# A change to a kernel

A Trainium2 kernel in raw Bass. Each change is traced through the code before it is run; then its result is given, and at the end why.

## The inputs

From the reference program:

~~~python
kernel_name = 'mk_metaformer_d1_conv_nhwc256_r2_0e5ce5'
~~~

The reference program's inputs, by name, type and shape:

~~~text
x: float32 [1, 192, 192, 128]
L0_conv_l_pair: float32 [1, 192, 192, 128]
L0_conv_protein_pair: float32 [1, 192, 192, 128]
L0_conv_inter_pair: float32 [1, 192, 192, 128]
L0_conv_z_mask: float32 [1, 192, 192]
L0_conv_ln_g: float32 [128]
L0_conv_ln_b: float32 [128]
L0_conv_lnc_g: float32 [64]
L0_conv_lnc_b: float32 [64]
L0_conv_Wg1: float32 [128, 64]
L0_conv_bg1: float32 [64]
L0_conv_Wg2: float32 [128, 64]
L0_conv_bg2: float32 [64]
L0_conv_Wg3: float32 [128, 64]
L0_conv_bg3: float32 [64]
L0_conv_W1: float32 [128, 64]
L0_conv_b1: float32 [64]
L0_conv_W2: float32 [128, 64]
L0_conv_b2: float32 [64]
L0_conv_W3: float32 [128, 64]
L0_conv_b3: float32 [64]
L0_conv_Wend: float32 [128, 128]
L0_conv_bend: float32 [128]
L0_conv_Wsum: float32 [64, 128]
L0_conv_bsum: float32 [128]
L0_ffn_Wr: float32 [128, 8]
L0_ffn_br: float32 [8]
L0_ffn_W1: float32 [8, 128, 256]
L0_ffn_b1: float32 [8, 256]
L0_ffn_W2: float32 [8, 256, 128]
L0_ffn_b2: float32 [8, 128]
L0_ffn_gamma: float32 [128]
L0_ffn_beta: float32 [128]
~~~

## The kernel

This version passes the check below. Parts that the changes do not touch are left out, as marked.

~~~python
from contextlib import ExitStack
import concourse.bass as bass
from concourse import mybir
F32 = mybir.dt.float32
F32R = mybir.dt.float32r
I32 = mybir.dt.int32
ALU = mybir.AluOpType
ACT = mybir.ActivationFunctionType
AX = mybir.AxisListType
P = 128
N = 192
CH = 128
# ... lines 13 to 15 left out
NBLK = N // BLOCK_A
# ... lines 17 to 22 left out
TOKENS = N * N
EXPERTS = 8
FF = 256
NCHUNK = 2 * FF // P
CAPACITY = -(-TOKENS * 5 // (4 * EXPERTS))
# ... lines 28 to 30 left out
CHUNKS = ((0, 8), (8, 16), (16, 24))
# ... lines 32 to 36 left out
class Chain:
    def __init__(self, eng, sem):
        self.eng, self.sem, self.count = eng, sem, 0
    def link(self, ins):
        self.count += 1
        ins.then_inc(self.sem, 1)
        self.eng.wait_ge(self.sem, self.count)
def load_tiles(eng, dst, src, n, sem, tiles=(0, TPB)):
# ... lines 45 to 69 left out
def ln_step(nc, dve, step, stepped, before, stats, work, channels, mulv, addv, rstd, shift, plus=0.0):
    v = nc.vector
    mean2, m2, diff, sq, var, t = (work[:, k, :] for k in range(6))
# ... lines 73 to 76 left out
        ins = v.tensor_tensor(work[:, 0:2, :].rearrange("p k w -> p w k"), stats[:, :, 1:3], stats[:, :, 4:6], ALU.add)
    elif step == 1:
        ins = v.tensor_tensor(diff, stats[:, :, 1], stats[:, :, 4], ALU.subtract)
    elif step == 2:
        ins = v.scalar_tensor_tensor(sq, diff, 0.25 * mulv, diff, ALU.mult, ALU.mult)
    elif step == 3:
        ins = v.scalar_tensor_tensor(var, m2, mulv / channels, sq, ALU.mult, ALU.add)
    elif step == 4:
        ins = v.tensor_scalar(var, var, addv, None, ALU.add)
    elif step < 5 + RSQRT_STEPS:
        ins = rsqrt_step(v, step - 5, y, t, var)
    else:
        ins = v.scalar_tensor_tensor(shift, mean2, -0.5, y, ALU.mult, ALU.mult)
# ... lines 90 to 97 left out
    mean2, m2, diff, sq, var, t = (part(work[:, q]) for q in range(6))
# ... lines 99 to 103 left out
        ins = v.tensor_tensor(work[:, 0:2, lo:hi, :].rearrange("p q k w -> p (k w) q"), of[:, :, 1:3], of[:, :, 4:6], ALU.add)
    elif step == 1:
        ins = v.tensor_tensor(diff, of[:, :, 1], of[:, :, 4], ALU.subtract)
    elif step == 2:
        ins = v.scalar_tensor_tensor(sq, diff, 0.25, diff, ALU.mult, ALU.mult)
# ... lines 109 to 112 left out
        ins = v.tensor_scalar(var, var, EPS5, None, ALU.add)
    elif step < 5 + RSQRT_STEPS:
        ins = rsqrt_step(v, step - 5, y, t, var)
    else:
        ins = v.scalar_tensor_tensor(shift, mean2, -0.5, y, ALU.mult, ALU.mult)
    ins.then_inc(stepped, 1)
def setup_parts(nc, d, s, ctx, ps):
    sb = lambda name, shape, dt=F32: ctx.enter_context(nc.sbuf_tensor(name, shape, dt))
    sem = lambda name: ctx.enter_context(nc.semaphore(name))
# ... lines 122 to 131 left out
    loaded, ident_made, const_made = sem("setup_loaded"), sem("ident_made"), sem("const_made")
    folds_made, folded, zm_turned, own = sem("folds_made"), sem("folded"), sem("zm_turned"), sem("setup_own")
# ... lines 134 to 145 left out
        half = slice(HID * h, HID * h + HID)
        more_loads += [(lnc_g[half, :], col(d["lnc_g"])), (lnc_b[half, :], col(d["lnc_b"])), (ws_raw[half, :], d["Wsum"])]
    n_loads = len(loads)
    def sync(sp):
        for dst, src in loads[0::2]:
            sp.dma_start(dst, src).then_inc(loaded, 16)
    def scalar(act):
        for dst, src in loads[1::2]:
            act.dma_start(dst, src).then_inc(loaded, 16)
    def gpsimd(pool):
        for dst, src in more_loads:
            pool.dma_start(dst, src).then_inc(more_loaded, 16)
        nc.gpsimd.memset(s["ident"][:], 0.0).then_inc(ident_made, 1)
        pool.wait_ge(ident_made, 1)
        nc.gpsimd.affine_select(out=s["ident"][:], in_=s["ident"][:], compare_op=ALU.not_equal, fill=1.0,
                                base=0, pattern=[[-1, P]], channel_multiplier=1).then_inc(ident_made, 1)
        nc.gpsimd.memset(s["ones"][:], 1.0).then_inc(const_made, 1)
        nc.gpsimd.memset(zeros[:], 0.0).then_inc(const_made, 1)
        nc.gpsimd.memset(s["ws2"][:], 0.0).then_inc(const_made, 1)
    def vector_first(dve):
        dve.wait_ge(const_made, 3)
        dve.wait_ge(loaded, 16 * n_loads)
        dve.wait_ge(more_loaded, 16 * len(more_loads))
        chain = Chain(dve, own)
        v = nc.vector
        chain.link(v.tensor_tensor(ln_b[:], ln_b[:], ln_g[:], ALU.subtract))
        chain.link(v.tensor_tensor(lnc_b[:], lnc_b[:], lnc_g[:], ALU.subtract))
        v.tensor_scalar(fold[:], zeros[:], ln_b[:, 0:1], 1.0 / CH, ALU.add, ALU.mult).then_inc(folds_made, 1)
        v.tensor_scalar(foldc[:], zeros[0:HID, :], lnc_b[0:HID, 0:1], 1.0 / HID, ALU.add, ALU.mult).then_inc(folds_made, 1)
        chain.link(v.tensor_scalar(bias_row[:, 0:512], bias_row[:, 0:512], 1.0 / CH, None, ALU.mult))
        v.tensor_scalar(bias_row[:, 512:640], bias_row[:, 512:640], 1.0 / HID, None, ALU.mult).then_inc(folds_made, 1)
# ... lines 177 to 196 left out
        ident = s["ident"]
        for bank, cols in ((2, slice(0, P)), (3, slice(P, N)), (4, slice(64, N))):
# ... lines 199 to 203 left out
        nc.tensor.matmul(ps[:, 0, :], s["ones"][0:1, :], bias_row[:, 0:512], start=False, stop=True).then_inc(folded, 1)
        nc.tensor.matmul(ps[:, 1, 0:CH], foldc[:], ws_raw[0:HID, :], start=True, stop=False)
        nc.tensor.matmul(ps[:, 1, 0:CH], s["ones"][0:1, :], bias_row[:, 512:640], start=False, stop=True).then_inc(folded, 1)
# ... lines 207 to 245 left out
def chain_step(nc, dve, step, stepped, before, stats, work, parts, rstd, shift, ready):
    v = nc.vector
    tiles = stats.shape[1]
    mean2, m2, diff, sq, var, t = (work[:, q, 0:tiles] for q in range(6))
# ... lines 250 to 253 left out
        ins = v.tensor_tensor(work[:, 0:2, 0:tiles].rearrange("p q w -> p w q"), stats[:, :, 1:3], stats[:, :, 4:6], ALU.add)
    elif step == 1:
        ins = v.tensor_tensor(diff, stats[:, :, 1], stats[:, :, 4], ALU.subtract)
    elif step == 2:
        ins = v.scalar_tensor_tensor(sq, diff, 0.25, diff, ALU.mult, ALU.mult)
    elif step == 3:
        ins = v.scalar_tensor_tensor(var, m2, 1.0 / CH, sq, ALU.mult, ALU.add)
# ... lines 261 to 264 left out
        ins = rsqrt_step(v, step - 5, y, t, var)
    elif step == LN_STEPS - 1:
        ins = v.scalar_tensor_tensor(shift, mean2, -0.5, y, ALU.mult, ALU.mult)
# ... lines 268 to 292 left out
def project_phase(nc, d, s):
    with ExitStack() as ctx:
        sb = lambda name, shape, dt=F32: ctx.enter_context(nc.sbuf_tensor(name, shape, dt))
        sem = lambda name: ctx.enter_context(nc.semaphore(name))
# ... lines 297 to 311 left out
        loaded = [[sem(f"loaded_{name}_{k}") for k in range(len(CHUNKS))] for name, _, _ in PASSES]
        statted = [sem("statted_early"), sem("statted_late")]
        coefs_ready, own, pool_passed = [sem("early_ready"), sem("late_ready")], sem("coef_stepped_a"), sem("pool_passed_a")
        q_made = sem("q_made")
        normed_act, normed_pool = sem("normed_act"), sem("normed_pool")
        turned, copied, projected = sem("turned"), sem("copied"), sem("projected")
# ... lines 318 to 322 left out
        block = ctx.enter_context(nc.Block())
# ... lines 324 to 340 left out
        def _(sp):
# ... lines 342 to 397 left out
        def norm(wait, engine_op, sem_out, n, G, which, last):
            if ahead(G, 3, last) is None:
                return
            count, (i, g, t0, size) = ahead(G, 3, last)
            if g == 0 or (i == 3 and t0 == IP_SPLIT):
                chain = chain_of(i, t0)[0]
                wait(coefs_ready[chain], n + count // NG_A + 1 + (chain == LATE and i == 3))
            for t in which(i, t0, size):
                ins = engine_op(tiles_in[i][:, t, :], coef_at(i, 0, t), coef_at(i, 1, t))
            ins.then_inc(sem_out, 1)
        @block.scalar
        def _(act):
            def op(x, r, b):
                return nc.scalar.activation(x, x, ACT.Identity, bias=b, scale=r)
            def copy_turned(n, count, grp):
                i, g, t0, size = grp
                act.wait_ge(turned, NG_A * n + count + 1)
                need(act, projected, NG_A * n + count - 1)
                if i == 0:
                    for k, (lo, _) in enumerate(CHUNKS):
                        if t0 == lo:
                            need(act, stored_xT[k], 16 * (n + count // NG_A))
                nc.scalar.copy(turned_x(count, i, t0, size), psT[:, count % 2, 0:size * P]).then_inc(copied, 1)
# ... lines 421 to 441 left out
        def _(pool):
# ... lines 443 to 474 left out
        def _(pe):
# ... lines 476 to 479 left out
            def turn(n, count, grp):
                i, g, t0, size = grp
                pe.wait_ge(normed_act, NG_A * n + count + 1)
                pe.wait_ge(normed_pool, NG_A * n + count + 1)
                need(pe, copied, NG_A * n + count - 1)
                for j in range(size):
                    ins = nc.tensor.transpose(psT[:, count % 2, j * P:j * P + P], tiles_in[i][:, t0 + j, :], s["ident"][:])
                ins.then_inc(turned, 1)
# ... lines 488 to 502 left out
        def _(dve):
            v = nc.vector
            chains = 0
            def stats_of(n, i, t):
# ... lines 507 to 509 left out
                chain, at = chain_of(i, t)
# ... lines 511 to 527 left out
            def body(n, last):
                for G, (i, g, t0, size) in enumerate(GROUPS_A):
# ... lines 530 to 533 left out
                    for k in range(max(len(coefs), len(tiles))):
                        if k < len(coefs):
                            chain, ahead_by, step = coefs[k]
# ... lines 537 to 576 left out
def mix_buffers(s):
    shared = s["shared"]
    X = 2 * TPB * CH
# ... lines 580 to 584 left out
def ffn_inputs(s):
    shared = s["shared"]
    X, H, B = 2 * TPB * CH, 8 * CH, TPB * CH
    return (shared[:, X + H:X + H + B].rearrange("p (t c) -> p t c", t=TPB),
            shared[:, X:X + H].rearrange("p (r t c) -> p r t c", r=2, t=4))
def triangle_phase(nc, d, s):
    with ExitStack() as ctx:
        sb = lambda name, shape, dt=F32: ctx.enter_context(nc.sbuf_tensor(name, shape, dt))
        sem = lambda name: ctx.enter_context(nc.semaphore(name))
# ... lines 594 to 604 left out
        loaded = s["operands_loaded"]
        turned, copied, summed, taken = sem("turned_b"), sem("copied_b"), sem("summed_b"), sem("taken_b")
        packed_act, packed_pool, packed_dve = sem("packed_act"), sem("packed_pool"), sem("packed_dve")
        block = ctx.enter_context(nc.Block())
# ... lines 609 to 621 left out
        def _(sp):
# ... lines 623 to 636 left out
        def _(pe):
            ident = s["ident"]
            def turn(Q):
                g, par, q = place(Q)
                if q == 0:
                    pe.wait_ge(loaded[par], 16 * N_LOADS * (g // 2 + 2 - par))
                need(pe, copied, Q - 1)
                wide, high = psT[:, Q % 2, 0, 0:2 * N], psT[:, Q % 2, 1, 0:2 * N]
                ends = lambda ap: ap.rearrange("p (e j) -> p e j", e=2)[:, :, P:N]
                for half, a in ((wide, 0), (high, P)):
                    for e in range(2):
                        nc.tensor.transpose(half[:, N * e:N * e + P], row(par, "ab1_low", a, 2 * q + e), ident[:])
                    ins = nc.tensor.transpose(ends(half), row(par, "ab1_high", a, 2 * q), ident[:])
                ins.then_inc(turned, 1)
# ... lines 651 to 672 left out
        def _(act):
            for Q in range(PAIRS_B):
                may_pack(act, Q)
                nc.scalar.copy(pp_now[:, Q % 2], pair_of(pp_low, Q)).then_inc(packed_act, 1)
                act.wait_ge(turned, Q + 1)
                nc.scalar.copy(ab1T[:, Q % 2].rearrange("p e j -> p (e j)"), psT[:, Q % 2, 0, 0:2 * N])
                nc.scalar.copy(sta_now[0:64, Q % 2].rearrange("p e j -> p (e j)"), psT[0:64, Q % 2, 1, 0:2 * N]).then_inc(copied, 1)
        @block.gpsimd
        def _(pool):
            for Q in range(PAIRS_B):
                may_pack(pool, Q)
                nc.gpsimd.tensor_copy(lp_now[:, Q % 2], pair_of(lp_low, Q))
                nc.gpsimd.tensor_copy(mov_now[:, Q % 2], pair_of(mov_high, Q)).then_inc(packed_pool, 1)
        @block.vector
        def _(dve):
# ... lines 688 to 692 left out
            def add(tiles, part):
# ... lines 694 to 702 left out
PAIRS = TPB // 2
CHUNK_OF = [k for k, (lo, hi) in enumerate(CHUNKS) for _ in range(lo, hi)]
def mix_phase(nc, d, s):
    with ExitStack() as ctx:
        sb = lambda name, shape, dt=F32: ctx.enter_context(nc.sbuf_tensor(name, shape, dt))
        sem = lambda name: ctx.enter_context(nc.semaphore(name))
# ... lines 709 to 711 left out
        coef_t, coef_2 = coefs[:, :, :, TRI_KIND, :], coefs[:, :, :, X2_KIND, :]
# ... lines 713 to 723 left out
        tri_normed_pool, turned, copied, projected, gated, tri_projected = (
# ... lines 725 to 729 left out
        y_made, x2_made, routed = sem("y_made"), sem("x2_made"), s["routed"]
        block = ctx.enter_context(nc.Block())
# ... lines 732 to 749 left out
        def to_measure(m, par, j):
            if isinstance(m, int) and (m, par) == (0, 0):
                block = (0, 1) if j < PAIRS // 2 else (1, 0)
# ... lines 753 to 755 left out
        def _(sp):
# ... lines 757 to 769 left out
            for par in range(2):
                for k in range(len(CHUNKS)):
                    sp.wait_ge(stored[par][k], 16 * NBLK // 2)
        def norm_tri(wait, op, sem_out, m, par, j, which):
# ... lines 774 to 776 left out
            if not isinstance(m, int) or PAIRS * n + j > 3:
                wait(turned, PAIRS * n + j - 3)
# ... lines 779 to 781 left out
        def _(act):
            def op(out, x, r, b):
                return nc.scalar.activation(out, x, ACT.Identity, bias=b, scale=r)
            def copy_turned(m, par, j):
                c = PAIRS * (2 * m + par) + j
                act.wait_ge(turned, c + 1)
                need(act, tri_projected, c - 1)
                nc.scalar.copy(triT[:, j % 2, :], psT[:, j % 2, 0:P]).then_inc(copied, 1)
# ... lines 790 to 805 left out
        def _(pool):
# ... lines 807 to 810 left out
            def slot(m, par, j):
# ... lines 812 to 816 left out
                pool.wait_ge(y_made, PAIRS * n + j + 1)
# ... lines 818 to 820 left out
                if not isinstance(m, int) or m > 0:
                    pool.wait_ge(routed, PAIRS * (n - 2) + j + 1)
                nc.gpsimd.tensor_tensor(x2[:, par, 2 * j:2 * j + 2, :], y[:, j % 2], x_in[:, par, 2 * j:2 * j + 2, :],
                                        ALU.add).then_inc(x2_made, 1)
# ... lines 825 to 828 left out
        def _(pe):
            w_end = s["w_all"][:, 6 * HID:6 * HID + CH]
            def turn(m, par, j):
                c = PAIRS * (2 * m + par) + j
                need(pe, copied, c - 1)
                pe.wait_ge(tri_normed_act, c + 1)
                pe.wait_ge(tri_normed_pool, c + 1)
                nc.tensor.transpose(psT[:, j % 2, 0:P], tri_n[:, j % 4].rearrange("p t c -> p (t c)"), s["ident"][:]
                                    ).then_inc(turned, 1)
            def slot(m, par, j):
# ... lines 839 to 860 left out
                if there(rm, rpar):
                    if pair == 0:
                        pe.wait_ge(coefs2_ready, 2 * rm + rpar + 1)
                    if pair % 2 == 1:
# ... lines 865 to 867 left out
                            ins = nc.tensor.matmul(s["psR"][32 * k:32 * k + 1, 0:CH], coef_2[:, rpar, 0, t:t + 1], x2[:, rpar, t, :],
                                                   start=False, stop=ends)
                        ins.then_inc(routed, 2)
            nc.tensor.matmul(s["psR"][:, 0:CH], s["ones"][0:HID, :], s["ws2"][0:HID, CH:2 * CH], start=True, stop=False)
# ... lines 872 to 874 left out
        def _(dve):
# ... lines 876 to 883 left out
            def coef_step(m, par, step):
# ... lines 885 to 896 left out
                elif step == LN_STEPS:
                    dve.wait_ge(stepped, before + LN_STEPS)
                    if tri_there:
                        v.tensor_scalar(now[:, 1, TRI_KIND, :], now[:, 1, TRI_KIND, :], 1.0, None, ALU.add).then_inc(shifted_t, 1)
                    if x2_there:
                        v.tensor_copy(s["coef_2"][:, :, bass.ds(TPB * (n - 2), TPB)], coef_2[:, par]).then_inc(coefs2_ready, 1)
# ... lines 903 to 906 left out
            def stats_x2(m, par, j):
                n = 2 * m + par
                dve.wait_ge(x2_made, PAIRS * n + j + 1)
# ... lines 910 to 940 left out
def load_x2(eng, d, s, n, k):
    lo, hi = CHUNKS[k]
    eng.dma_start(s["x2"][:, lo:hi, :].rearrange("p t c -> p (t c)"),
                  d["s_x2"][bass.ds(n, 1), :, lo * CH:hi * CH].rearrange("o p c -> (o p) c")).then_inc(s["x2_loaded"][k], 16)
def norm_x2(nc, s, n, g, i):
    t = 4 * g + i
    r, b = (s["coef_2"][:, q, bass.ds(TPB * n + t, 1)] for q in range(2))
# ... lines 948 to 1094 stand in the diff
            for lo, hi in (((0, 6),) if n < NBLK - 2 else ((0, 3), (3, 6)) if n < NBLK - 1 else ((0, 4), (4, 6)))]
CHAIN_D = {G: c for c, (first, end) in enumerate(CHAINS_D) for G in range(first, end)}
CHAIN_SPLIT = 7
STEPS_D = {}
for _c, (_first, _end) in enumerate(CHAINS_D):
    for _step in range(LN_STEPS):
        STEPS_D.setdefault(_end + 1 + (_step >= CHAIN_SPLIT and _end < SLOTS_D), []).append((_c, _step))
# ... lines 1102 to 1114 left out
U_RING = 4
def ffn_phase(nc, d, s):
    with ExitStack() as ctx:
        sb = lambda name, shape, dt=F32: ctx.enter_context(nc.sbuf_tensor(name, shape, dt))
        sem = lambda name: ctx.enter_context(nc.semaphore(name))
        G4 = 4 * CH
        x2 = s["x2"]
        x2b, vv, o_buf = sb("x2_beta", [P, 2, TPB, CH]), sb("ffn_sum", [P, 2, TPB, CH]), sb("out_buf", [P, TPB, CH])
        xh, xb, u = s["xh_d"], sb("xh_b2", [P, 3, 4, CH]), sb("u_d", [P, U_RING, 4, CH])
        xT_high, xT_low = sb("xT_high", [P, 2, G4], F32R), sb("xT_low", [P, 2, G4], F32R)
        hT = sb("hT", [P, 2, NCHUNK, G4])
# ... lines 1126 to 1132 stand in the diff
        xb_made, x2b_made, v_made, u_made, u_made_dve, u_made_pool, scaled, final = (
            sem(k) for k in ("xb_made", "x2b_made", "v_made", "u_made", "u_made_dve", "u_made_pool", "scaled", "final"))
        split = sem("split_d")
        statted, stepped = sem("statted_d"), sem("coef_stepped_d")
        block = ctx.enter_context(nc.Block())
# ... lines 1138 to 1143 left out
        def _(sp):
            def store(G):
                n, par, g = place(G)
                k = g // 2
                lo, hi = CHUNKS[k]
                sp.wait_ge(final, G + 1)
                if hi <= LOW:
                    sp.dma_start(d["out"][bass.ds(BLOCK_A * n + lo, hi - lo), 0:P, :].rearrange("a b c -> b a c"),
                                 o_buf[:, lo:hi, :]).then_inc(stored[k], 16)
                else:
# ... lines 1154 to 1159 stand in the diff
                    sp.wait_ge(x2b_made, S + 1)
                    load_x2(sp, d, s, S // NG + 1, S % NG // 2)
                for G in SCALED_IN.get(S - 1, []):
                    if G % 2 == 1:
                        store(G)
            for k in range(len(CHUNKS)):
                sp.wait_ge(stored[k], 16 * CHUNK_DMAS[k] * NBLK)
        def chain_done(eng, G):
            eng.wait_ge(stepped, LN_STEPS * (CHAIN_D[G] + 1))
# ... lines 1169 to 1174 left out
        @block.scalar
        def _(act):
            def op(out, x, r, b):
                return nc.scalar.activation(out, x, ACT.Identity, bias=b, scale=r)
            def copy_turned(G):
# ... lines 1180 to 1186 stand in the diff
                        act.wait_ge(raised, NCHUNK * S + f + 1)
# ... lines 1188 to 1194 stand in the diff
                    need(act, final, G - U_RING + 1)
                    scale_op(op, G, range(2) if G in HALVED_D else range(4), u_made)
        @block.tensor
        def _(pe):
            def turn(G):
                pe.wait_ge(normed, G + 1)
                need(pe, split, G - 1)
                for i in range(4):
                    ins = nc.tensor.transpose(psT[:, G % 2, i * P:i * P + P], xh[:, G % 2, i, :], s["ident"][:])
                ins.then_inc(turned, 1)
            def lower(G):
                pe.wait_ge(gelued, NCHUNK * (G + 1))
# ... lines 1207 to 1227 stand in the diff
        @block.gpsimd
        def _(pool):
            def op(out, x, r, b):
                return nc.gpsimd.tensor_scalar(out, x, r, b, ALU.mult, ALU.add)
            def spread(row):
                return row.unsqueeze(1).broadcast_to([P, 4, CH])
            def times_gamma(G):
# ... lines 1235 to 1242 left out
                nc.gpsimd.tensor_tensor(u[:, G % U_RING], u[:, G % U_RING], spread(s["gamma"][:]), ALU.mult).then_inc(scaled, 1)
            def add_rows(G):
# ... lines 1245 to 1247 left out
                need(pool, v_made, G - 2)
                nc.gpsimd.tensor_tensor(xb[:, G % 3], xh[:, G % 2], spread(s["b2"][:]), ALU.add).then_inc(xb_made, 1)
                if 4 * g == CHUNKS[k][0]:
                    pool.wait_ge(loaded[k], 16 * (n + 1))
# ... lines 1252 to 1257 stand in the diff
                    times_gamma(G)
                if S + 1 < SLOTS_D:
                    add_rows(S + 1)
        @block.vector
        def _(dve):
            v = nc.vector
            def norm(G, i):
                n, par, g = place(G)
                if i == 0:
                    k = CHUNK_OF[4 * g]
                    if 4 * g == CHUNKS[k][0]:
                        dve.wait_ge(loaded[k], 16 * (n + 1))
                    need(dve, turned, G - 1)
                    need(dve, xb_made, G - 1)
                norm_x2(nc, s, n, g, i)
            def split_low(G):
                dve.wait_ge(copied, G + 1)
                need(dve, raised, NCHUNK * (G - 1))
                v.tensor_tensor(xT_low[:, G % 2, :], psT[:, G % 2, :], xT_high[:, G % 2, :].bitcast(F32), ALU.subtract
                                ).then_inc(split, 1)
# ... lines 1278 to 1293 left out
                        coef[:, par, 0, tiles], coef[:, par, 1, tiles])
            def add_residual(G):
                n, par, g = place(G)
# ... lines 1297 to 1303 stand in the diff
                need(dve, final, G - U_RING + 1)
                scale_op(lambda out, x, r, b: v.tensor_scalar(out, x, r, b, ALU.mult, ALU.add), G, range(2, 4), u_made_dve)
            def finish(G):
                n, par, g = place(G)
                k = CHUNK_OF[4 * g]
                dve.wait_ge(scaled, G + 1)
                if 4 * g == CHUNKS[k][0]:
# ... lines 1311 to 1317 stand in the diff
                    if 2 <= S < SLOTS_D + 2:
                        stats_of(S - 2, i)
                for i in range(4):
                    if S + 2 < SLOTS_D:
# ... lines 1322 to 1328 stand in the diff
                        scale_late(G)
                for link in STEPS_D.get(S, []):
                    coef_step(*link)
                if S < SLOTS_D:
# ... lines 1333 to 1339 left out
def metaformer_kernel(nc, x, l_pair, protein_pair, inter_pair, z_mask, ln_g, ln_b, lnc_g, lnc_b, Wg1, bg1, Wg2, bg2,
                      Wg3, bg3, W1, b1, W2, b2, W3, b3, Wend, bend, Wsum, bsum, Wr, br, W1e, b1e, W2e, b2e, gamma, beta, out):
    grid = lambda ap: ap.rearrange("o a b c -> (o a) b c")
    d = dict(x=grid(x), lp=grid(l_pair), pp=grid(protein_pair), ip=grid(inter_pair), zm=z_mask.rearrange("o a b -> (o a) b"),
             ln_g=ln_g, ln_b=ln_b, lnc_g=lnc_g, lnc_b=lnc_b, Wg1=Wg1, bg1=bg1, Wg2=Wg2, bg2=bg2, Wg3=Wg3, bg3=bg3,
             W1=W1, b1=b1, W2=W2, b2=b2, W3=W3, b3=b3, Wend=Wend, bend=bend, Wsum=Wsum, bsum=bsum,
             Wr=Wr, br=br, W1e=W1e, b1e=b1e, W2e=W2e, b2e=b2e, gamma=gamma, beta=beta, out=grid(out))
# ... lines 1347 to 1352 left out
    with ExitStack() as ctx:
        s = {}
        for name, shape in (("ident", [P, P]), ("ones", [P, P]), ("w_all", [P, 6 * HID + CH]), ("ws2", [P, 2 * CH]),
                            ("mask", [P, NBLK * TPB]), ("coef_2", [P, 2, NBLK * TPB]),
                            ("w1", [P, 2 * FF]), ("w2", [P, NCHUNK, CH]), ("b1", [P, NCHUNK]), ("b2", [P, CH]),
                            ("gamma", [P, CH]), ("beta", [P, CH])):
# ... lines 1359 to 1361 left out
        s["x2_loaded"] = [ctx.enter_context(nc.semaphore(f"loaded_d_{k}")) for k in range(len(CHUNKS))]
        s["normed_d"], s["routed"] = (ctx.enter_context(nc.semaphore(k)) for k in ("normed_d", "routed"))
        chunk_sems = lambda name: [ctx.enter_context(nc.semaphore(f"{name}_{k}")) for k in range(len(CHUNKS))]
        s["loaded_x"] = [chunk_sems(f"loaded_xc{par}") for par in range(2)]
        s["loaded_xT"] = [chunk_sems(f"loaded_xT{par}") for par in range(2)]
        s["operands_loaded"] = [ctx.enter_context(nc.semaphore(f"loaded_{k}")) for k in ("even", "odd")]
        s["shared"] = ctx.enter_context(nc.sbuf_tensor("shared", [P, SPARE + len(PASSES) * TPB * CH], F32))
        s["operands"] = operand_views(s["shared"])
        s["x2"], s["xh_d"] = ffn_inputs(s)
        with nc.sbuf_tensor("tri", [P, NBLK * TPB, HID], F32) as tri:
# ... lines 1372 to 1381 stand in the diff
_FFN = ['Wr', 'br', 'W1', 'b1', 'W2', 'b2', 'gamma', 'beta']
_INS = ['x'] + ['L0_conv_' + n for n in _CONV] + ['L0_ffn_' + n for n in _FFN]
def kernel(**inputs):
# ... lines 1385 to 1398 left out
~~~

## The check

Each version is built for the chip and then run in the instruction-level simulator with its race detector on. The run must end, and the outputs must be finite and agree with the reference within bounds. A version can fail by a data race, a semaphore race, a deadlock, NaN or inf, wrong values, a read of memory that it has not written, or a refusal by the build. The simulator fills memory that was never written with NaN and refuses most reads of bytes that still belong to an earlier tile.

## Change 1, to the kernel above

~~~diff
--- before.py
+++ after.py
@@ -948,147 +948,168 @@
     ins = nc.vector.tensor_scalar(s["xh_d"][:, g % 2, i, :], s["x2"][:, t, :], r, b, ALU.mult, ALU.add)
     if i == 3:
         ins.then_inc(s["normed_d"], 1)
-def route_phase(nc, d, s):
-    with ExitStack() as ctx:
-        sb = lambda name, shape, dt=F32: ctx.enter_context(nc.sbuf_tensor(name, shape, dt))
-        sem = lambda name: ctx.enter_context(nc.semaphore(name))
-        E = EXPERTS
-        wr, br = sb("wr", [CH, E]), sb("br", [1, E])
-        shift_sum = sb("shift_sum", [P, 1])
-        mean, mean_col = sb("mean_rows", [P, CH]), sb("mean_col", [CH, 1])
-        vec = sb("router_rows", [1, 12, E])
-        scal = sb("router_scalars", [1, 16])
-        sq = sb("router_squares", [1, 3, E, E])
-        pick = sb("router_picks", [1, 2, E])
-        pick_v = sb("router_pick_v", [1, 2, E])
-        chosen, w_pair = sb("chosen", [1, 2], I32), sb("w_pair", [1, 2])
-        chosen_f, val = sb("chosen_f", [1, 2]), sb("chosen_val", [1, 2])
-        w_col = sb("w_col", [P, 2])
-        w2_raw, b2_raw = sb("w2_raw", [P, NCHUNK, CH]), sb("b2_raw", [1, 2, CH])
-        b2_row, b1_rows = sb("b2_row", [1, CH]), sb("b1_rows", [NCHUNK, P])
-        ps = ctx.enter_context(nc.psum_tensor("ps_route", [P, 4, 512], F32))
-        loaded, below_made, own, own_a = sem("route_loaded"), sem("below_made"), sem("dve_own_r"), sem("act_exp")
-        summed_shift, mean_made, turned, mean_kept, logits = (
-            sem(k) for k in ("summed_shift", "mean_made", "mean_turned", "mean_kept", "logits"))
-        max_made, probs_ready, gap_made, chosen_made, experts_loaded = (
-            sem(k) for k in ("max_made", "probs_ready", "gap_made", "chosen_made", "experts_loaded"))
-        weights_made, weights_spread, b1_turned, b2_made, b2_spread = (
-            sem(k) for k in ("weights_made", "weights_spread", "b1_turned", "b2_made", "b2_spread"))
-        block = ctx.enter_context(nc.Block())
-        affine_loaded = sem("affine_loaded")
-        below = sq[:, 2]
-        @block.gpsimd
-        def _(pool):
-            nc.gpsimd.memset(below, 1.0).then_inc(below_made, 1)
-            pool.wait_ge(below_made, 1)
-            nc.gpsimd.affine_select(out=below, in_=below, compare_op=ALU.is_gt, fill=0.0, base=0,
-                                    pattern=[[1, E], [-1, E]], channel_multiplier=0).then_inc(below_made, 1)
-        @block.sync
-        def _(sp):
-            sp.dma_start(wr[:], d["Wr"]).then_inc(loaded, 16)
-            sp.dma_start(br[:], d["br"].rearrange("(o e) -> o e", o=1)).then_inc(loaded, 16)
-            for k in range(len(CHUNKS)):
-                load_x2(sp, d, s, 0, k)
-            for k in ("gamma", "beta"):
-                sp.dma_start(s[k][:], d[k].rearrange("(o c) -> o c", o=1).broadcast_to([P, CH])).then_inc(affine_loaded, 16)
-            sp.wait_ge(chosen_made, 1)
-            for k in range(2):
-                e = sp.value_load(chosen[0:1, k:k + 1], min_val=0, max_val=E - 1)
-                at = bass.ds(e, 1)
-                half = slice(k * FF // P, (k + 1) * FF // P)
-                sp.dma_start(s["w1"][:, k * FF:(k + 1) * FF], d["W1e"][at].rearrange("o c f -> (o c) f")).then_inc(experts_loaded, 16)
-                sp.dma_start(w2_raw[:, half, :], d["W2e"][at].rearrange("o (c p) d -> p (o c) d", p=P)).then_inc(experts_loaded, 16)
-                sp.dma_start(b1_rows[half, :], d["b1e"][at].rearrange("o (c p) -> (o c) p", p=P)).then_inc(experts_loaded, 16)
-                sp.dma_start(b2_raw[0:1, k, :], d["b2e"][at]).then_inc(experts_loaded, 16)
-            sp.wait_ge(experts_loaded, 8 * 16)
-            sp.wait_ge(affine_loaded, 2 * 16)
-        @block.tensor
-        def _(pe):
-            ones = s["ones"]
-            pe.wait_ge(summed_shift, 1)
-            nc.tensor.matmul(ps[:, 0, 0:1], ones[:], shift_sum[:], start=True, stop=False)
-            pe.wait_ge(mean_made, 1)
-            nc.tensor.matmul(ps[:, 0, 0:1], mean[:], ones[:, 0:1], start=False, stop=True).then_inc(turned, 1)
-            pe.wait_ge(mean_kept, 1)
-            pe.wait_ge(loaded, 32)
-            nc.tensor.matmul(ps[0:1, 1, 0:E], mean_col[:], wr[:], start=True, stop=False)
-            nc.tensor.matmul(ps[0:1, 1, 0:E], ones[0:1, 0:1], br[:], start=False, stop=True).then_inc(logits, 1)
-            pe.wait_ge(weights_made, 1)
-            nc.tensor.matmul(ps[:, 2, 0:2], ones[0:1, :], w_pair[:], start=True, stop=True).then_inc(weights_spread, 1)
-            pe.wait_ge(experts_loaded, 8 * 16)
-            nc.tensor.transpose(ps[:, 0, 0:NCHUNK], b1_rows[:], s["ident"][0:NCHUNK, 0:NCHUNK]).then_inc(b1_turned, 1)
-            pe.wait_ge(b2_made, 1)
-            nc.tensor.matmul(ps[:, 3, 0:CH], ones[0:1, :], b2_row[:], start=True, stop=True).then_inc(b2_spread, 1)
-        @block.scalar
-        def _(act):
-            act.wait_ge(max_made, 1)
-            nc.scalar.activation(vec[:, 0], ps[0:1, 1, 0:E], ACT.Exp, bias=scal[:, 0:1], accum_out=scal[:, 1:2]).then_inc(own_a, 1)
-            act.wait_ge(probs_ready, 1)
-            nc.scalar.activation(vec[:, 3], vec[:, 2], ACT.Exp, bias=scal[:, 3:4], accum_out=scal[:, 4:5]).then_inc(own_a, 1)
-            act.wait_ge(gap_made, 1)
-            nc.scalar.activation(scal[:, 6:7], scal[:, 5:6], ACT.Exp).then_inc(own_a, 1)
-        @block.vector
-        def _(dve):
-            chain = Chain(dve, own)
-            v = nc.vector
-            L = chain.link
-            v.reduce_sum(shift_sum[:], s["coef_2"][:, 1, :], AX.X).then_inc(summed_shift, 1)
-            dve.wait_ge(s["routed"], PAIRS * NBLK)
-            v.tensor_copy(mean[:], s["psR"][:, 0:CH]).then_inc(mean_made, 1)
-            dve.wait_ge(turned, 1)
-            v.tensor_scalar(mean_col[:], ps[:, 0, 0:1], 1.0 / TOKENS, None, ALU.mult).then_inc(mean_kept, 1)
-            dve.wait_ge(logits, 1)
-            L(v.reduce_max(scal[:, 2:3], ps[0:1, 1, 0:E], AX.X))
-            v.tensor_scalar(scal[:, 0:1], scal[:, 2:3], -1.0, None, ALU.mult).then_inc(max_made, 1)
-            dve.wait_ge(own_a, 1)
-            L(v.reciprocal(scal[:, 7:8], scal[:, 1:2]))
-            L(v.tensor_scalar(vec[:, 1], vec[:, 0], scal[:, 7:8], None, ALU.mult))
-            L(v.tensor_scalar(vec[:, 2], vec[:, 1], CAPACITY / TOKENS, None, ALU.min))
-            L(v.reduce_max(scal[:, 2:3], vec[:, 2], AX.X))
-            v.tensor_scalar(scal[:, 3:4], scal[:, 2:3], -1.0, None, ALU.mult).then_inc(probs_ready, 1)
-            by_f = vec[:, 2].unsqueeze(1).broadcast_to([1, E, E])
-            by_e = vec[:, 2].unsqueeze(2).broadcast_to([1, E, E])
-            dve.wait_ge(below_made, 2)
-            v.tensor_tensor(sq[:, 0], by_f, by_e, ALU.is_gt)
-            L(v.tensor_tensor(sq[:, 1], by_f, by_e, ALU.is_equal))
-            L(v.tensor_tensor(sq[:, 1], sq[:, 1], below, ALU.mult))
-            L(v.tensor_tensor(sq[:, 0], sq[:, 0], sq[:, 1], ALU.add))
-            v.reduce_sum(vec[:, 4], sq[:, 0], AX.X)
-            L(v.reduce_sum(vec[:, 5], below, AX.X))
-            for k in range(2):
-                ins = v.tensor_scalar(pick[:, k], vec[:, 4], float(k), None, ALU.is_equal)
-            L(ins)
-            L(v.tensor_tensor(pick_v[:], pick[:], vec[:, 5].unsqueeze(1).broadcast_to([1, 2, E]), ALU.mult))
-            L(v.reduce_sum(chosen_f[:], pick_v[:], AX.X))
-            v.tensor_copy(chosen[:], chosen_f[:]).then_inc(chosen_made, 1)
-            dve.wait_ge(own_a, 2)
-            L(v.reciprocal(scal[:, 8:9], scal[:, 4:5]))
-            L(v.tensor_scalar(vec[:, 6], vec[:, 3], scal[:, 8:9], None, ALU.mult))
-            L(v.tensor_tensor(pick_v[:], pick[:], vec[:, 6].unsqueeze(1).broadcast_to([1, 2, E]), ALU.mult))
-            L(v.reduce_sum(val[:], pick_v[:], AX.X))
-            v.tensor_tensor(scal[:, 5:6], val[:, 1:2], val[:, 0:1], ALU.subtract).then_inc(gap_made, 1)
-            dve.wait_ge(own_a, 3)
-            L(v.tensor_scalar(scal[:, 9:10], scal[:, 6:7], 1.0, None, ALU.add))
-            L(v.reciprocal(w_pair[:, 0:1], scal[:, 9:10]))
-            v.tensor_tensor(w_pair[:, 1:2], scal[:, 6:7], w_pair[:, 0:1], ALU.mult).then_inc(weights_made, 1)
-            dve.wait_ge(s["x2_loaded"][0], 16)
-            for g in range(2):
-                for k in range(4):
-                    norm_x2(nc, s, 0, g, k)
-            dve.wait_ge(weights_spread, 1)
-            L(v.tensor_copy(w_col[:], ps[:, 2, 0:2]))
-            dve.wait_ge(experts_loaded, 8 * 16)
-            L(v.tensor_scalar(b2_raw[:, 1, :], b2_raw[:, 1, :], w_col[0:1, 1:2], None, ALU.mult))
-            v.scalar_tensor_tensor(b2_row[:], b2_raw[:, 0, :], w_col[0:1, 0:1], b2_raw[:, 1, :], ALU.mult, ALU.add).then_inc(b2_made, 1)
-            for k in range(2):
-                half = slice(k * FF // P, (k + 1) * FF // P)
-                v.tensor_scalar(s["w2"][:, half, :], w2_raw[:, half, :], w_col[:, k:k + 1], None, ALU.mult)
-            L(v.tensor_copy(s["w1_high"][:], s["w1"][:]))
-            v.tensor_tensor(s["w1_low"][:], s["w1"][:], s["w1_high"][:].bitcast(F32), ALU.subtract)
-            dve.wait_ge(b2_spread, 1)
-            v.tensor_copy(s["b2"][:], ps[:, 3, 0:CH])
-            dve.wait_ge(b1_turned, 1)
-            v.tensor_copy(s["b1"][:], ps[:, 0, 0:NCHUNK])
+def route_parts(nc, d, s, sb, sem, psH, psY):
+    E = EXPERTS
+    wr, br = sb("wr", [CH, E]), sb("br", [1, E])
+    shift_sum = sb("shift_sum", [P, 1])
+    mean, mean_col = sb("mean_rows", [P, CH]), sb("mean_col", [CH, 1])
+    vec = sb("router_rows", [1, 12, E])
+    scal = sb("router_scalars", [1, 16])
+    sq = sb("router_squares", [1, 3, E, E])
+    pick = sb("router_picks", [1, 2, E])
+    pick_v = sb("router_pick_v", [1, 2, E])
+    pick_col, pick_w, b2_weights = sb("pick_col", [E, 2]), sb("pick_w", [E, 2]), sb("b2_weights", [E, P])
+    chosen, w_pair = sb("chosen", [1, 2], I32), sb("w_pair", [1, 2])
+    chosen_f, val = sb("chosen_f", [1, 2]), sb("chosen_val", [1, 2])
+    w_col = sb("w_col", [P, 2])
+    w2_raw = sb("w2_raw", [P, NCHUNK, CH])
+    b1_all, b2_all = sb("b1_all", [E, FF]), sb("b2_all", [E, CH])
+    loaded, below_made, own, own_a = sem("route_loaded"), sem("below_made"), sem("dve_own_r"), sem("act_exp")
+    biases_loaded = sem("biases_loaded")
+    summed_shift, mean_made, turned, mean_kept, logits = (
+        sem(k) for k in ("summed_shift", "mean_made", "mean_turned", "mean_kept", "logits"))
+    max_made, probs_ready, gap_made, picks_made, chosen_made = (
+        sem(k) for k in ("max_made", "probs_ready", "gap_made", "picks_made", "chosen_made"))
+    w1_loaded, w2_loaded = ([sem(f"{name}_loaded_{k}") for k in range(2)] for name in ("w1", "w2"))
+    weights_made, weights_spread, picks_turned, picks_kept, w_col_made = (
+        sem(k) for k in ("weights_made", "weights_spread", "picks_turned", "picks_kept", "w_col_made"))
+    b1_summed, b2_weighted, b2_summed, gelu_ready = (sem(k) for k in ("b1_summed", "b2_weighted", "b2_summed", "gelu_ready"))
+    affine_loaded, w1_made, w2_made, b1_made, b2_made = (sem(k) for k in ("affine_loaded", "w1_made", "w2_made", "b1_made", "b2_made"))
+    below = sq[:, 2]
+    half_of = lambda k: slice(k * FF // P, (k + 1) * FF // P)
+    def load_expert(eng, k):
+        eng.wait_ge(chosen_made, 1)
+        at = bass.ds(eng.value_load(chosen[0:1, k:k + 1], min_val=0, max_val=E - 1), 1)
+        eng.dma_start(s["w1"][:, k * FF:(k + 1) * FF], d["W1e"][at].rearrange("o c f -> (o c) f")).then_inc(w1_loaded[k], 16)
+        eng.dma_start(w2_raw[:, half_of(k), :], d["W2e"][at].rearrange("o (c p) d -> p (o c) d", p=P)).then_inc(w2_loaded[k], 16)
+    def sync(sp):
+        sp.dma_start(wr[:], d["Wr"]).then_inc(loaded, 16)
+        sp.dma_start(br[:], d["br"].rearrange("(o e) -> o e", o=1)).then_inc(loaded, 16)
+        for k in range(len(CHUNKS)):
+            load_x2(sp, d, s, 0, k)
+        sp.dma_start(b1_all[:], d["b1e"]).then_inc(biases_loaded, 16)
+        sp.dma_start(b2_all[:], d["b2e"]).then_inc(biases_loaded, 16)
+        for k in ("gamma", "beta"):
+            sp.dma_start(s[k][:], d[k].rearrange("(o c) -> o c", o=1).broadcast_to([P, CH])).then_inc(affine_loaded, 16)
+        load_expert(sp, 0)
+    def scalar(act):
+        act.wait_ge(max_made, 1)
+        nc.scalar.activation(vec[:, 0], psH[0:1, 1, 0:E], ACT.Exp, bias=scal[:, 0:1], accum_out=scal[:, 1:2]).then_inc(own_a, 1)
+        act.wait_ge(probs_ready, 1)
+        nc.scalar.activation(vec[:, 3], vec[:, 2], ACT.Exp, bias=scal[:, 3:4], accum_out=scal[:, 4:5]).then_inc(own_a, 1)
+        load_expert(act, 1)
+        act.wait_ge(gap_made, 1)
+        nc.scalar.activation(scal[:, 6:7], scal[:, 5:6], ACT.Exp).then_inc(own_a, 1)
+    def gpsimd(pool):
+        nc.gpsimd.memset(below, 1.0).then_inc(below_made, 1)
+        pool.wait_ge(below_made, 1)
+        nc.gpsimd.affine_select(out=below, in_=below, compare_op=ALU.is_gt, fill=0.0, base=0,
+                                pattern=[[1, E], [-1, E]], channel_multiplier=0).then_inc(below_made, 1)
+        pool.wait_ge(w_col_made, 1)
+        for k in range(2):
+            pool.wait_ge(w2_loaded[k], 16)
+            nc.gpsimd.tensor_scalar(s["w2"][:, half_of(k), :].rearrange("p f c -> p (f c)"),
+                                    w2_raw[:, half_of(k), :].rearrange("p f c -> p (f c)"),
+                                    w_col[:, k:k + 1], None, ALU.mult).then_inc(w2_made, 1)
+        pool.wait_ge(affine_loaded, 2 * 16)
+        pool.wait_ge(b2_made, 1)
+    def tensor_first(pe):
+        ones = s["ones"]
+        pe.wait_ge(summed_shift, 1)
+        nc.tensor.matmul(psH[:, 0, 0:1], ones[:], shift_sum[:], start=True, stop=False)
+        pe.wait_ge(mean_made, 1)
+        nc.tensor.matmul(psH[:, 0, 0:1], mean[:], ones[:, 0:1], start=False, stop=True).then_inc(turned, 1)
+        pe.wait_ge(mean_kept, 1)
+        pe.wait_ge(loaded, 32)
+        nc.tensor.matmul(psH[0:1, 1, 0:E], mean_col[:], wr[:], start=True, stop=False)
+        nc.tensor.matmul(psH[0:1, 1, 0:E], ones[0:1, 0:1], br[:], start=False, stop=True).then_inc(logits, 1)
+        pe.wait_ge(picks_made, 1)
+        for k in range(2):
+            ins = nc.tensor.matmul(psY[1][0:E, k:k + 1], pick[:, k, :], ones[0:1, 0:1], start=True, stop=True)
+        ins.then_inc(picks_turned, 1)
+    def tensor_late(pe):
+        pe.wait_ge(picks_kept, 1)
+        pe.wait_ge(biases_loaded, 2 * 16)
+        for f in range(NCHUNK):
+            k, c = divmod(f, FF // P)
+            ins = nc.tensor.matmul(psH[:, 3, f:f + 1], b1_all[:, c * P:c * P + P], pick_col[:, k:k + 1], start=True, stop=True)
+        ins.then_inc(b1_summed, 1)
+        pe.wait_ge(weights_made, 1)
+        nc.tensor.matmul(psH[:, 2, 0:2], s["ones"][0:1, :], w_pair[:], start=True, stop=True).then_inc(weights_spread, 1)
+        pe.wait_ge(b2_weighted, 1)
+        nc.tensor.matmul(psY[0][:, 0:CH], b2_weights[:], b2_all[:], start=True, stop=True).then_inc(b2_summed, 1)
+    def vector_first(dve, norm_first):
+        chain = Chain(dve, own)
+        v = nc.vector
+        L = chain.link
+        v.reduce_sum(shift_sum[:], s["coef_2"][:, 1, :], AX.X).then_inc(summed_shift, 1)
+        dve.wait_ge(s["routed"], PAIRS * NBLK)
+        v.tensor_copy(mean[:], s["psR"][:, 0:CH]).then_inc(mean_made, 1)
+        dve.wait_ge(turned, 1)
+        v.tensor_scalar(mean_col[:], psH[:, 0, 0:1], 1.0 / TOKENS, None, ALU.mult).then_inc(mean_kept, 1)
+        dve.wait_ge(logits, 1)
+        L(v.reduce_max(scal[:, 2:3], psH[0:1, 1, 0:E], AX.X))
+        v.tensor_scalar(scal[:, 0:1], scal[:, 2:3], -1.0, None, ALU.mult).then_inc(max_made, 1)
+        dve.wait_ge(own_a, 1)
+        L(v.reciprocal(scal[:, 7:8], scal[:, 1:2]))
+        L(v.tensor_scalar(vec[:, 1], vec[:, 0], scal[:, 7:8], None, ALU.mult))
+        L(v.tensor_scalar(vec[:, 2], vec[:, 1], CAPACITY / TOKENS, None, ALU.min))
+        L(v.reduce_max(scal[:, 2:3], vec[:, 2], AX.X))
+        v.tensor_scalar(scal[:, 3:4], scal[:, 2:3], -1.0, None, ALU.mult).then_inc(probs_ready, 1)
+        by_f = vec[:, 2].unsqueeze(1).broadcast_to([1, E, E])
+        by_e = vec[:, 2].unsqueeze(2).broadcast_to([1, E, E])
+        dve.wait_ge(below_made, 2)
+        v.tensor_tensor(sq[:, 0], by_f, by_e, ALU.is_gt)
+        L(v.tensor_tensor(sq[:, 1], by_f, by_e, ALU.is_equal))
+        L(v.tensor_tensor(sq[:, 1], sq[:, 1], below, ALU.mult))
+        L(v.tensor_tensor(sq[:, 0], sq[:, 0], sq[:, 1], ALU.add))
+        v.reduce_sum(vec[:, 4], sq[:, 0], AX.X)
+        L(v.reduce_sum(vec[:, 5], below, AX.X))
+        for k in range(2):
+            ins = v.tensor_scalar(pick[:, k], vec[:, 4], float(k), None, ALU.is_equal)
+        L(ins)
+        L(v.tensor_tensor(pick_v[:], pick[:], vec[:, 5].unsqueeze(1).broadcast_to([1, 2, E]), ALU.mult))
+        L(v.reduce_sum(chosen_f[:], pick_v[:], AX.X))
+        v.tensor_copy(chosen[:], chosen_f[:]).then_inc(chosen_made, 1)
+        dve.wait_ge(chosen_made, 1)
+        v.sem_inc(picks_made, 1)
+        dve.wait_ge(own_a, 2)
+        L(v.reciprocal(scal[:, 8:9], scal[:, 4:5]))
+        L(v.tensor_scalar(vec[:, 6], vec[:, 3], scal[:, 8:9], None, ALU.mult))
+        L(v.tensor_tensor(pick_v[:], pick[:], vec[:, 6].unsqueeze(1).broadcast_to([1, 2, E]), ALU.mult))
+        L(v.reduce_sum(val[:], pick_v[:], AX.X))
+        v.tensor_tensor(scal[:, 5:6], val[:, 1:2], val[:, 0:1], ALU.subtract).then_inc(gap_made, 1)
+        norm_first()
+        dve.wait_ge(picks_turned, 1)
+        v.tensor_copy(pick_col[:], psY[1][0:E, 0:2]).then_inc(picks_kept, 1)
+        dve.wait_ge(own_a, 3)
+        L(v.tensor_scalar(scal[:, 9:10], scal[:, 6:7], 1.0, None, ALU.add))
+        L(v.reciprocal(w_pair[:, 0:1], scal[:, 9:10]))
+        v.tensor_tensor(w_pair[:, 1:2], scal[:, 6:7], w_pair[:, 0:1], ALU.mult).then_inc(weights_made, 1)
+    def split_weights(dve, k):
+        v = nc.vector
+        cols = slice(k * FF, (k + 1) * FF)
+        dve.wait_ge(w1_loaded[k], 16)
+        v.tensor_copy(s["w1_high"][:, cols], s["w1"][:, cols]).then_inc(w1_made, 1)
+        dve.wait_ge(w1_made, 2 * k + 1)
+        v.tensor_tensor(s["w1_low"][:, cols], s["w1"][:, cols], s["w1_high"][:, cols].bitcast(F32), ALU.subtract).then_inc(w1_made, 1)
+    def vector_biases(dve):
+        v = nc.vector
+        dve.wait_ge(weights_spread, 1)
+        v.tensor_copy(w_col[:], psH[:, 2, 0:2]).then_inc(w_col_made, 1)
+        dve.wait_ge(picks_kept, 1)
+        dve.wait_ge(w_col_made, 1)
+        v.tensor_tensor(pick_w[:], pick_col[:], w_col[0:E, :], ALU.mult).then_inc(w_col_made, 1)
+        dve.wait_ge(w_col_made, 2)
+        v.tensor_scalar(b2_weights[:], s["ones"][0:E, :], pick_w[:, 0:1], pick_w[:, 1:2], ALU.mult, ALU.add).then_inc(b2_weighted, 1)
+        dve.wait_ge(b1_summed, 1)
+        v.tensor_copy(s["b1"][:], psH[:, 3, 0:NCHUNK]).then_inc(b1_made, 1)
+    def vector_last(dve):
+        dve.wait_ge(b2_summed, 1)
+        nc.vector.tensor_copy(s["b2"][:], psY[0][:, 0:CH]).then_inc(b2_made, 1)
+    return dict(sync=sync, scalar=scalar, gpsimd=gpsimd, tensor_first=tensor_first, tensor_late=tensor_late,
+                vector_first=vector_first, split_weights=split_weights, vector_biases=vector_biases, vector_last=vector_last,
+                w1_made=w1_made, w2_made=w2_made, b1_made=b1_made, b2_made=b2_made, w2_loaded=w2_loaded)
 GROUPS_D = TPB // 4
 SLOTS_D = GROUPS_D * NBLK
 CHAINS_D = [(GROUPS_D * n + lo, GROUPS_D * n + hi) for n in range(NBLK)
@@ -1126,7 +1147,8 @@
         stats, work, coef = sb("stats_d", [P, TPB, 6]), sb("work_d", [P, 6, TPB]), sb("coef_d", [P, 2, 2, TPB])
         psT = ctx.enter_context(nc.psum_tensor("psT_d", [P, 2, 512], F32))
         psH = ctx.enter_context(nc.psum_tensor("psH_d", [P, NCHUNK, 512], F32))
-        psY = ctx.enter_context(nc.psum_tensor("psY_d", [P, 2, 512], F32))
+        psY = [ctx.enter_context(nc.psum_tensor("psY_d", [P, 512], F32)), s["psR"]]
+        route = route_parts(nc, d, s, sb, sem, psH, psY)
         loaded, stored = s["x2_loaded"], [sem(f"stored_out_{i}") for i in range(len(CHUNKS))]
         normed = s["normed_d"]
         turned, copied, raised, gelued, lowered = (sem(f"{k}_d") for k in ("turned", "copied", "raised", "gelued", "lowered"))
@@ -1154,6 +1176,7 @@
                     for h in range(2):
                         sp.dma_start(d["out"][bass.ds(BLOCK_A * n + HALF_A * h, HALF_A), P:N, :].rearrange("a b c -> b a c"),
                                      o_buf[64 * h:64 * h + 64, lo:hi, :]).then_inc(stored[k], 16)
+            route["sync"](sp)
             for S in range(LAST_D + 1):
                 if S + NG < SLOTS_D and S % 2 == 1:
                     sp.wait_ge(normed, S + 1)
@@ -1180,7 +1203,10 @@
                 act.wait_ge(turned, G + 1)
                 need(act, raised, NCHUNK * (G - 1))
                 nc.scalar.copy(xT_high[:, G % 2, :], psT[:, G % 2, :]).then_inc(copied, 1)
+            route["scalar"](act)
             copy_turned(0)
+            copy_turned(1)
+            act.wait_ge(route["b1_made"], 1)
             for S in range(LAST_D + 1):
                 if S < SLOTS_D:
                     for f in range(NCHUNK):
@@ -1188,7 +1214,7 @@
                         if f == 0:
                             need(act, lowered, S - 1)
                         nc.scalar.activation(hT[:, S % 2, f, :], psH[:, f, :], ACT.Gelu, bias=s["b1"][:, f:f + 1]).then_inc(gelued, 1)
-                if S + 1 < SLOTS_D:
+                if 1 <= S < SLOTS_D - 1:
                     copy_turned(S + 1)
                 for G in SCALED_IN.get(S, []):
                     chain_done(act, G)
@@ -1207,21 +1233,29 @@
                 need(pe, v_made, G - 1)
                 for i in range(4):
                     for f in range(NCHUNK):
-                        ins = nc.tensor.matmul(psY[:, G % 2, i * CH:i * CH + CH], hT[:, G % 2, f, i * P:i * P + P],
+                        ins = nc.tensor.matmul(psY[G % 2][:, i * CH:i * CH + CH], hT[:, G % 2, f, i * P:i * P + P],
                                                s["w2"][:, f, :], start=(f == 0), stop=(f == NCHUNK - 1))
                 ins.then_inc(lowered, 1)
+            route["tensor_first"](pe)
             turn(0)
+            turn(1)
+            route["tensor_late"](pe)
             for G in range(SLOTS_D):
                 pe.wait_ge(copied, G + 1)
                 pe.wait_ge(split, G + 1)
                 for f in range(NCHUNK):
+                    if G == 0:
+                        pe.wait_ge(route["w1_made"], 2 + 2 * (f * P // FF))
                     need(pe, gelued, NCHUNK * (G - 1) + f + 1)
                     high, low = (s[w][:, f * P:f * P + P] for w in ("w1_high", "w1_low"))
                     nc.tensor.matmul(psH[:, f, :], high, xT_high[:, G % 2, :], start=True, stop=False)
                     nc.tensor.matmul(psH[:, f, :], high, xT_low[:, G % 2, :], start=False, stop=False)
                     nc.tensor.matmul(psH[:, f, :], low, xT_high[:, G % 2, :], start=False, stop=True).then_inc(raised, 1)
-                if G + 1 < SLOTS_D:
+                if 1 <= G < SLOTS_D - 1:
                     turn(G + 1)
+                if G == 1:
+                    pe.wait_ge(route["w2_made"], 2)
+                    pe.wait_ge(route["b2_made"], 1)
                 if G > 0:
                     lower(G - 1)
             lower(SLOTS_D - 1)
@@ -1252,6 +1286,7 @@
                 need(pool, final, G - 2 * NG + 1)
                 nc.gpsimd.tensor_tensor(x2b[:, par, 4 * g:4 * g + 4, :], x2[:, 4 * g:4 * g + 4, :], spread(s["beta"][:]),
                                         ALU.add).then_inc(x2b_made, 1)
+            route["gpsimd"](pool)
             add_rows(0)
             for S in range(LAST_D + 1):
                 for G in SCALED_IN.get(S - 1, []):
@@ -1297,7 +1332,7 @@
                 dve.wait_ge(lowered, G + 1)
                 dve.wait_ge(xb_made, G + 1)
                 need(dve, scaled, G - 2 * NG + 1)
-                v.tensor_tensor(vv[:, par, 4 * g:4 * g + 4, :], psY[:, G % 2, :].rearrange("p (t c) -> p t c", t=4), xb[:, G % 3],
+                v.tensor_tensor(vv[:, par, 4 * g:4 * g + 4, :], psY[G % 2][:].rearrange("p (t c) -> p t c", t=4), xb[:, G % 3],
                                 ALU.add).then_inc(v_made, 1)
             def scale_late(G):
                 chain_done(dve, G)
@@ -1311,7 +1346,17 @@
                     need(dve, stored[k], 16 * CHUNK_DMAS[k] * n)
                 tiles = slice(4 * g, 4 * g + 4)
                 v.tensor_tensor(o_buf[:, tiles, :], u[:, G % U_RING], x2b[:, par, tiles, :], ALU.add).then_inc(final, 1)
+            def norm_first():
+                for G in range(2):
+                    for i in range(4):
+                        norm(G, i)
+            route["vector_first"](dve, norm_first)
             split_low(0)
+            route["vector_biases"](dve)
+            route["split_weights"](dve, 0)
+            route["split_weights"](dve, 1)
+            split_low(1)
+            route["vector_last"](dve)
             for S in range(LAST_D + 1):
                 ready = SCALED_IN.get(S - 1, [])
                 for i in range(4):
@@ -1322,7 +1367,7 @@
                         norm(S + 2, i)
                 if S < SLOTS_D and ready:
                     finish(ready[0])
-                if S + 1 < SLOTS_D:
+                if 1 <= S < SLOTS_D - 1:
                     split_low(S + 1)
                 for G in SCALED_IN.get(S, []):
                     if G in TAIL_D:
@@ -1372,10 +1417,8 @@
             s["tri"] = tri
             project_phase(nc, d, s)
             triangle_phase(nc, d, s)
-            with nc.psum_tensor("psR", [P, 512], F32) as psR:
-                s["psR"] = psR
-                mix_phase(nc, d, s)
-                route_phase(nc, d, s)
+            s["psR"] = ctx.enter_context(nc.psum_tensor("psR", [P, 512], F32))
+            mix_phase(nc, d, s)
         ffn_phase(nc, d, s)
 _CONV = ['l_pair', 'protein_pair', 'inter_pair', 'z_mask', 'ln_g', 'ln_b', 'lnc_g', 'lnc_b', 'Wg1', 'bg1', 'Wg2', 'bg2',
          'Wg3', 'bg3', 'W1', 'b1', 'W2', 'b2', 'W3', 'b3', 'Wend', 'bend', 'Wsum', 'bsum']
~~~

### Trace

1. The hunks in order.
- Hunk 1: `route_phase` becomes `route_parts`, run inside the FFN block. Router PSUM moves to `psH` banks 0 to 3, `psY[0]` and `psY[1]`. New tiles: `pick_col`, `pick_w`, `b2_weights`, `b1_all`, `b2_all`. New semaphores per expert. `w2` scaling moves to GpSimd. Expert 1 is loaded from ACT.
- Hunk 2: `psY` becomes a list, one new bank plus `s["psR"]`.
- Hunks 3 to 8: each engine calls its route part first. `copy_turned(1)`, `turn(1)` and `split_low(1)` leave the loops. New waits on `w1_made`, `w2_made`, `b1_made`, `b2_made`.
- Last hunk: `psR` is allocated in the outer `ctx`, inside `with nc.sbuf_tensor("tri", ...)`.

2. PSUM space. `psT` 2 + `psH` 4 (NCHUNK = 512/128) + `psY_d` 1 + `psR` 1 = 8 banks, which fits exactly. `psR` now outlives `tri`; the allocator's code for that release order is not printed. The largest SBUF addition is `w2_raw`, 4×128×4 = 2048 bytes per partition; the total cannot be formed.

3. Waits removed with the old block end. It covered `experts_loaded`, `affine_loaded`, and the writes of `w1_high/low`, `w2`, `b1` and `b2`.
- `w1`: `w1_made` goes 1, 2 for k=0 and 3, 4 for k=1. PE waits 2 for f=0,1 and 4 for f=2,3. These match.
- `w2`: `pe.wait_ge(route["w2_made"], 2)` precedes `lower(0)`.
- `b1`: ACT waits `b1_made` before the first Gelu.
- `b2`, `gamma`, `beta`: Pool waits `affine_loaded` 32 and `b2_made` before `add_rows(0)`.

4. Deadlock walk.
- PE `tensor_first` needs `picks_made`, which DVE gives before `norm_first`.
- `turn(0)` and `turn(1)` need `normed` 1 and 2. `norm(0..1)` asks `need(..., G - 1)` of at most 0, and `loaded[0]` at 16 comes from `route["sync"]`.
- ACT gets `gap_made` before `norm_first`, then does both copies.
- `tensor_late` needs `picks_kept` and `weights_made`, the end of `vector_first`. `split_low(0)` needs only `copied` 1.
- `vector_biases` gets `weights_spread` and `b1_summed`, both issued before PE's `b2_weighted` wait.
- `vector_last` gets `b2_summed`, then the loops start.
No cycle forms.

5. Router banks of `psH`.
- Bank 0: DVE's read raises `mean_kept`, which PE awaits.
- Bank 1: read by DVE `reduce_max`, then by ACT after `max_made`. ACT's read raises `own_a` 1, DVE waits it, and PE's later FFN writes follow `picks_made`.
- Bank 2: the DVE copy raises `w_col_made` 1, ahead of `b2_weighted`, which PE awaits before the FFN loop.
- Bank 3: the DVE copy to `s["b1"]` precedes `split_weights`, whose `w1_made` 4 gates f=3. Does that cover a read by an earlier DVE instruction? The Trainium skill, "PSUM — Partial Sum Buffer", states the VectorE queue is strict FIFO. `dve.wait_ge(w1_made, 1)` also sits between them. Closed.
- Four `start=True` matmuls share bank 3 at columns 0 to 3. Each clears bits only and nothing accumulates, so the data stays.

6. `psY[1]`, which is `psR`. DVE's copy to `mean` raises `mean_made`, awaited by PE before the pick matmuls. The `pick_col` copy raises `picks_kept`, awaited long before `lower(1)`. For `psY[0]`, `b2_made` is awaited at G == 1 before `lower(0)` overwrites it.

7. `psT` bank pairing. ACT reads bank G%2 and DVE's `split_low(G)` waits `copied` G+1 before reading the same bank. `turn(2)` at G=1 needs `split` 1. `copy_turned(1)` needs `raised` 0 and writes the unused slot 1. In the loop, S=1 copies group 2 after `raised` 4, and S = SLOTS_D−2 copies the last group. The counts per semaphore are unchanged.

8. `xh` reuse. `norm(2, 0)` at S=0 waits `turned` 1 and `xb_made` 1. The Pool read of `xh[:, 0]` in `add_rows(0)` follows `b2_made`, which DVE raises after `norm_first`. The start of `add_rows` is left out. Ordered through that chain.

9. Operands and first writers.
- The pick matmul has stationary `pick[:, k, :]` [1,8] and moving [1,1], giving out [8,1]. Column k is the one-hot vector, and both columns are written before the copy.
- The b1 matmul is `b1_all[:, cP:cP+P]` [8,128] against `pick_col[:, k]`, giving expert k's slice c. This equals the old row order `half`.
- GpSimd's `tensor_scalar` reads only SBUF (`w2_raw`, `w_col`), which is legal.
- `pick` is read by PE after `picks_made`. That bare `sem_inc` follows `dve.wait_ge(chosen_made, 1)`, so the writes have completed.
- `biases_loaded` is awaited at the full 32.

10. The value of `b2`. The old row was w0·b2[e0] + w1·b2[e1]. Now `pick_w[e,k] = pick_col[e,k] * w_col[e,k]`, and `b2_weights[e,p] = 1 * pick_w[e,0] + pick_w[e,1]`. The matmul sums over e against `b2_all`, which gives the same row on every partition. The inputs are ordered by `w_col_made` 1 and 2.

11. `w_col_made` has two increments and two waiters. Pool waits for 1 and reads `w_col`. Can the second increment meet that wait first? It is issued only after `dve.wait_ge(w_col_made, 1)`, so the count passes through 1 by the copy alone. Pool reading while DVE reads `w_col` is read against read.

12. `w2_made`. Two Pool increments are awaited only at 2. They write disjoint halves, each behind its own `w2_loaded[k]`.

13. DVE scratch reuse. `pick_v` is rewritten after a linked `reduce_sum`. `scal[:, 5:6]` passes through `gap_made` and `scal[:, 6:7]` through `own_a` 3. ACT writes column 6 while DVE touches column 8; the bytes differ. `load_expert(act, 1)` waits `chosen_made`, which does not depend on `own_a` 2.

14. `routed`. DVE waits `PAIRS * NBLK` as before. The `x2` loads go into `shared` after the mix block has ended. `coef_2` was written in that earlier block.

15. Last DMAs. SP no longer waits for the expert loads, but each has a consumer wait: `w1_loaded` on DVE and `w2_loaded` on Pool. `loaded` is awaited at 32 by PE.

16. Weighing. No printed line shows an unordered access, a cycle or a changed value. The riskiest new access is the FFN write of `psH[:, 3]` over the bank DVE reads for `s["b1"]`. It is closed by `pe.wait_ge(route["w1_made"], 2 + 2 * (f * P // FF))`, although no semaphore of that copy itself is awaited by PE. Lesser risks lie in unprinted parts: the release order of `tri` against `psR`, and the SBUF total. The forecast is a pass.

Verdict before the run: it passes the check (chance of passing: 66 in 100).

### Result

The version passed the check. It also gave the right result on a Trainium2 chip.

## Why change 1 passed

A near version failed with a data race:

~~~text
PsumBankConflict: PSUM bank conflict (core 0): PE WRITE(psY_d) and the earlier DVE READ(psY_d) both use PSUM bank 7, partitions 0-31, and nothing orders them: the earlier instruction is DVE instruction #3146 and engine PE is only synchronized with DVE instructions through #3145.
Prior Instruction I-24507 : DVE TensorCopy wait:S[b1_summed]>=1 out=[dt.float32@b1_set:[[4, 128], [1, 4]]] in=[dt.float32@psY_d_set+8:[[512, 128], [1, 4]]]  update:S[b1_made]++1
[cut]
~~~

From that version to this one (the hunks that bear on the fault; 2 others are left out):

~~~diff
--- before.py
+++ after.py
@@ -1033,10 +1033,10 @@
         for f in range(NCHUNK):
             k, c = divmod(f, FF // P)
-            ins = nc.tensor.matmul(psY[0][:, 8 + f:9 + f], b1_all[:, c * P:c * P + P], pick_col[:, k:k + 1], start=True, stop=True)
+            ins = nc.tensor.matmul(psH[:, 3, f:f + 1], b1_all[:, c * P:c * P + P], pick_col[:, k:k + 1], start=True, stop=True)
         ins.then_inc(b1_summed, 1)
         pe.wait_ge(weights_made, 1)
         nc.tensor.matmul(psH[:, 2, 0:2], s["ones"][0:1, :], w_pair[:], start=True, stop=True).then_inc(weights_spread, 1)
         pe.wait_ge(b2_weighted, 1)
-        nc.tensor.matmul(psY[0][:, P:P + CH], b2_weights[:], b2_all[:], start=True, stop=True).then_inc(b2_summed, 1)
+        nc.tensor.matmul(psY[0][:, 0:CH], b2_weights[:], b2_all[:], start=True, stop=True).then_inc(b2_summed, 1)
     def vector_first(dve, norm_first):
         chain = Chain(dve, own)
@@ -1104,8 +1104,8 @@
         v.tensor_scalar(b2_weights[:], s["ones"][0:E, :], pick_w[:, 0:1], pick_w[:, 1:2], ALU.mult, ALU.add).then_inc(b2_weighted, 1)
         dve.wait_ge(b1_summed, 1)
-        v.tensor_copy(s["b1"][:], psY[0][:, 8:8 + NCHUNK]).then_inc(b1_made, 1)
+        v.tensor_copy(s["b1"][:], psH[:, 3, 0:NCHUNK]).then_inc(b1_made, 1)
     def vector_last(dve):
         dve.wait_ge(b2_summed, 1)
-        nc.vector.tensor_copy(s["b2"][:], psY[0][:, P:P + CH]).then_inc(b2_made, 1)
+        nc.vector.tensor_copy(s["b2"][:], psY[0][:, 0:CH]).then_inc(b2_made, 1)
     return dict(sync=sync, scalar=scalar, gpsimd=gpsimd, tensor_first=tensor_first, tensor_late=tensor_late,
                 vector_first=vector_first, split_weights=split_weights, vector_biases=vector_biases, vector_last=vector_last,
~~~

The deciding rule comes from the Trainium skill, "PSUM — Partial Sum Buffer": two engines must be ordered per bank and quadrant, even at disjoint columns. The message applies the same rule.

The near version put the b1 sums at `psY[0][:, 8 + f:9 + f]` and the b2 product at `psY[0][:, P:P + CH]`, in one bank. The message names the read: I-24507, DVE #3146, the copy into `s["b1"]` from `psY_d_set+8`. The PE write is cut off. It is likely the `b2_weights` matmul, whose wait on `b2_weighted` is met by the DVE instruction just before that copy; this fits "through #3145".

That wait and that DVE order also stand in the passing version. There the copy reads `psH[:, 3, 0:NCHUNK]`, so the b2 matmul writes a bank this copy does not touch.

The risk moves to bank 3 of `psH`, next written by the f = 3 matmul at G = 0. `pe.wait_ge(route["w1_made"], 2 + 2 * (f * P // FF))` asks for 2 + 2·(384 // 256) = 4. `split_weights(dve, 1)` raises that count, later on DVE than the copy. By the message's counting, a wait on a later DVE instruction covers the earlier one.

This version was also right on a chip; no chip run of the near version is shown.

The trace in hindsight. The forecast was right. Step 5 decided it, closing bank 3 with `w1_made` 4. Step 6 checked `psY[0]` only against `lower(0)`, and skipped the b2 matmul's own write, where the near version likely broke.

Step 1 is false in "Hunks 3 to 8": the diff has 11 hunks, and that group is 3 to 10.

Step 13 is false in "ACT writes column 6 while DVE touches column 8": both column 8 instructions are linked before `gap_made`, which ACT awaits first.

Steps 4, 7 and 8 rested on the unprinted `need`, steps 4 and 8 also on `place`, step 14 on the block end. The pass settles the SBUF total and the `tri`/`psR` release order.

To carry over. When small results are packed into PSUM banks borrowed from another phase, list for each matmul every earlier VectorE or ScalarE read of that bank, whatever the columns. With no explicit drain or all-engine barrier between the two, check that the semaphore PE awaits is raised by that read or by a later compute instruction of the same engine, or behind a wait on one of these, not by the one before it.
